# A change to a kernel

A Trainium2 kernel in Tile. Each change is traced through the code before it is run; then its result is given, and at the end why.

## The inputs

From the reference program:

~~~python
kernel_name = 'mk_adaln_ffn_d2_seqx_r4_0cfc04'
~~~

The reference program's inputs, by name, type and shape:

~~~text
x: float32 [128, 64, 512]
cond_2048: float32 [128, 512]
L0_cond_W_ih: float32 [512, 1536]
L0_cond_W_hh: float32 [512, 1536]
L0_cond_b_ih: float32 [1536]
L0_cond_b_hh: float32 [1536]
L0_ffn_weight: float32 [512, 512]
L0_ffn_bias: float32 [512]
L1_cond_b: float32 [512]
L1_ffn_gate_w: float32 [64, 512]
L1_ffn_w_gate: float32 [64, 512, 352]
L1_ffn_w_up: float32 [64, 512, 352]
L1_ffn_w_down: float32 [64, 352, 512]
L1_ffn_sw_gate: float32 [512, 704]
L1_ffn_sw_up: float32 [512, 704]
L1_ffn_sw_down: float32 [704, 512]
~~~

## The kernel

This version passes the check below. Parts that the changes do not touch are left out, as marked.

~~~python
from contextlib import ExitStack, nullcontext
import concourse.bass as bass
import concourse.tile as tile
from concourse import mybir
from concourse.masks import make_identity
from concourse._compat import with_exitstack
F32 = mybir.dt.float32
BF16 = mybir.dt.bfloat16
I32 = mybir.dt.int32
U8 = mybir.dt.uint8
F32R = mybir.dt.float32r
AF = mybir.ActivationFunctionType
ALU = mybir.AluOpType
AX = mybir.AxisListType
PSUM = bass.MemoryType.PSUM
DRAM = bass.MemoryType.DRAM
P = 128
B = 128
T = 64
D = 512
KD = D // P
NE = 64
TOPK = 6
CAP = 64
EI = 352
SI = 704
NT = B * T
NPAD = 64
TW = D + NE
DS = 16
NSL = D // 2 // DS
EPS = 1e-10
def expert_chunks():
    return [(c * P, min(P, EI - c * P)) for c in range((EI + P - 1) // P)]
@with_exitstack
def adaln_ffn_kernel(
    ctx: ExitStack,
    tc: tile.TileContext,
    x: bass.AP,
    xT: bass.AP,
    cond: bass.AP,
    taps: bass.AP,
    w_ih: bass.AP,
    w_hh: bass.AP,
    b_ih: bass.AP,
    b_hh: bass.AP,
    wfT: bass.AP,
    fbias: bass.AP,
# ... lines 49 to 57 left out
):
    nc = tc.nc
    dram = ctx.enter_context(tc.tile_pool(name="dram", bufs=1, space=DRAM))
    x1c = dram.tile([2 * NSL, T, B, DS], F32, name="x1c")
    tab = dram.tile([NT + NPAD, TW], F32, name="tab")
    tzd = dram.tile([2 * NSL, 2, T, DS, T // 2], F32, name="tzd")
    xts = dram.tile([T // 2, P, D], F32, name="xts")
    const = ctx.enter_context(tc.tile_pool(name="const", bufs=1))
    ident = const.tile([P, P], F32, name="ident")
    make_identity(nc, ident)
    before = const.tile([P, P], BF16, name="before")
    nc.gpsimd.memset(before, 1.0)
    nc.gpsimd.affine_select(
        out=before,
        in_=before,
        compare_op=ALU.is_gt,
        fill=0.0,
        base=0,
# ... lines 76 to 78 left out
    ci = const.tile([P, 1], I32, name="ci")
    nc.gpsimd.iota(ci, pattern=[[0, 1]], base=0, channel_multiplier=1)
    c2i = const.tile([P, CAP], I32, name="c2i")
    nc.gpsimd.iota(c2i, pattern=[[2, CAP]], base=0, channel_multiplier=0)
    def load_rows(dst, src):
        return nc.sync.dma_start(out=dst, in_=src.rearrange("(k p) n -> p k n", p=P))
    conv = ExitStack()
    tzs, xcs = [], []
    cb = conv.enter_context(
        tc.tile_pool(name="cb", bufs=1, side="right", reuse_waits="tile")
    ).tile([P, D], F32, name="cb")
    def conv_buffers(i):
        cv = conv.enter_context(
            tc.tile_pool(name=f"cv{i}", bufs=1, side="right", reuse_waits="tile")
        )
        tz = cv.tile([P, 2, 2, DS, T // 2], F32, name=f"tz{i}")
        tzs.append(tz)
        xcs.append(cv.tile([P, B, DS], F32, name=f"xc{i}"))
    def clear(i):
        nc.gpsimd.memset(tzs[i], 0.0)
    NCB = 4
# ... lines 100 to 103 left out
    HALVES = [(0, T // 2), (1, 0)]
    def toeplitz(q):
        for u, s0 in HALVES:
            i = nc.sync.dma_start(
                out=tzd[q, u, s0:],
                in_=bass.AP(
                    taps.tensor,
                    taps.offset + q * DS * 2 * T + s0 + u * T // 2,
                    [[1, T - s0], [2 * T, DS], [1, T // 2]],
                ),
            )
            tc.keep_in_program_order(i)
        nc.sync.dma_start(
            out=x1c[q, :TAIL].rearrange("s (r b) e -> (s r) (b e)", r=8), in_=zrow[: 8 * TAIL, : B * DS // 8]
        )
    def load_toeplitz(sl):
        for hf in range(2):
            for u, s0 in HALVES:
                (nc.sync if sl < NCB else nc.gpsimd).dma_start(
                    out=tzs[sl % NCB][2 * s0 + hf :: 2, hf, u], in_=tzd[2 * sl + hf, u, s0:]
                )
    def load_steps(sl, steps):
        for hf in range(2):
            nc.sync.dma_start(
                out=xcs[sl % NCB][2 * steps.start + hf : 2 * steps.stop : 2],
                in_=x1c[2 * sl + hf, steps],
            )
    TAIL = 2
    def load_piece(sl):
        load_toeplitz(sl)
        load_steps(sl, slice(0, T))
    LAST = 16
    grouped = []
    def conv_group(sl, g, ps):
        ps = ps.rearrange("p (j h t) -> p j h t", j=4, h=2)
        for j in range(4):
            for r in range(2):
                rows = slice(r * B // 2, (r + 1) * B // 2)
                i = nc.tensor.matmul(
                    ps[rows, j].rearrange("p h (u t) -> p h u t", u=2),
                    xcs[sl % NCB][:, rows, g * 4 + j],
                    tzs[sl % NCB][:, :, :, g * 4 + j, :],
                    start=True,
                    stop=True,
                )
        grouped.append(i)
        return ps
    HK = KD // 2
    HD = D // 2
    gis_ = ExitStack()
    ps_gi = gis_.enter_context(tc.tile_pool(name="ps_gi", bufs=1, space=PSUM))
    with (
        tc.tile_pool(name="io0", bufs=3) as io0,
        tc.tile_pool(name="xp", bufs=2) as xpp,
        tc.tile_pool(name="gi", bufs=9) as gip,
        tc.tile_pool(name="gt", bufs=2) as gtp,
        tc.tile_pool(name="el0", bufs=2) as el0,
        tc.tile_pool(name="w0", bufs=1) as w0,
        tc.tile_pool(name="ps_gh", bufs=1, space=PSUM) as ps_gh,
        tc.tile_pool(name="ps_f", bufs=1, space=PSUM) as ps_f,
    ):
        xps, xns = {}, {}
        def load_pair(t, queue=nc.gpsimd):
            xp = xpp.tile([P, 2, KD, B], F32, name="xp")
            queue.dma_start(out=xp, in_=xT[t : t + 2].rearrange("t p k b -> p t k b"))
            xps[t] = xp
        def load_x(t):
            xn = io0.tile([P, D], F32, name="xn")
            (nc.sync if t < 3 else nc.gpsimd).dma_start(out=xn, in_=x[:, t, :])
            xns[t] = xn
        xps[0] = xpp.tile([P, 2, KD, B], F32, name="xp")
        h = el0.tile([P, D], F32, name="h")
        whh = [w0.tile([P, KD, D], F32, name=f"whh{c}") for c in range(3)]
        sgn = w0.tile([P, KD, D], F32R, name="sgn")
        bhn = w0.tile([P, D], F32, name="bhn")
        fb = w0.tile([P, D], F32, name="fb")
        scale = w0.tile([P, 1], F32, name="scale")
        zrow = w0.tile([NPAD, TW], F32, name="zrow")
        ones = w0.tile([P, P], F32, name="ones")
        part = w0.tile([P, T], F32, name="part")
        total = w0.tile([P, 1], F32, name="total")
        half = w0.tile([P, 1], F32, name="half")
        nhalf = w0.tile([P, 1], F32, name="nhalf")
        wi_ = ExitStack()
        wi = wi_.enter_context(tc.tile_pool(name="wi", bufs=1))
        bi = wi.tile([P, 3 * D], F32, name="bi")
        wb = {
            (k, n): wi.tile([P, HK, HD], F32, name=f"w{k}{n}") for k in range(2) for n in range(2)
        }
        wih = {c: wi.tile([P, KD, D], F32, name=f"wih{c}") for c in (1, 2)}
        xc0 = xcs[0].rearrange("p b e -> p (b e)")
        cols = [slice(c * D, (c + 1) * D) for c in range(3)]
        def repeated(dst, row):
            nc.sync.dma_start(out=dst, in_=row.partition_broadcast(P))
        def load_block(k, n):
            load_rows(wb[k, n], w_ih[k * HD : (k + 1) * HD, n * HD : (n + 1) * HD])
        bh = {}
        def load_biases(c):
            repeated(bi[:, cols[c]], b_ih[cols[c]])
            if c != 2:
                bh[c] = el0.tile([P, D], F32, name="r")
                repeated(bh[c], b_hh[cols[c]])
        nc.sync.dma_start(out=xps[0][:, 0, :HK], in_=xT[0, :, :HK])
        load_block(0, 0)
        nc.sync.dma_start(out=xps[0][:, 1], in_=xT[1])
        load_block(0, 1)
        load_block(1, 1)
        load_biases(0)
        nc.sync.dma_start(out=xps[0][:, 0, HK:], in_=xT[0, :, HK:])
        load_block(1, 0)
        for c in (2, 1):
            load_rows(wih[c], w_ih[:, cols[c]])
            load_biases(c)
        nc.sync.dma_start(out=h, in_=cond)
        load_pair(2, nc.sync)
        for c in (0, 2, 1):
            load_rows(whh[c], w_hh[:, cols[c]])
            if c == 0:
                repeated(bhn, b_hh[cols[2]])
        repeated(fb, fbias)
        repeated(cb, cbias)
        nc.gpsimd.memset(zrow, 0.0)
        nc.sync.dma_start(out=tab[NT : NT + NPAD, :], in_=zrow)
        nc.sync.dma_start(out=out[NT : NT + NPAD, :], in_=zrow[:, :D])
        nc.vector.memset(ones, 1.0)
        ps = ps_f.tile([P, D], F32, name="psf")
        for _ in range(7):
            nc.tensor.matmul(ps[:, :P], ones, ones, start=True, stop=True)
        wsum = {}
        def prepare(c):
            if c == 0:
                w11, w12, w21, w22 = (wb[k, n] for k in range(2) for n in range(2))
            else:
                w = wih[c]
                w11, w12 = w[:, :HK, :HD], w[:, :HK, HD:]
                w21, w22 = w[:, HK:, :HD], w[:, HK:, HD:]
            t1, t2, t4 = (wi.tile([P, HK, HD], F32, name=f"t{n}{c}") for n in (1, 2, 4))
            todo = [
                (t1, w12, w11, ALU.subtract),
                (t2, w22, t1, ALU.subtract),
                (w12, w22, w12, ALU.subtract),
                (t4, w21, t2, ALU.subtract),
            ]
            if c in bh:
                b = bi[:, cols[c]]
                todo.insert(3, (b, b, bh[c], ALU.add))
            if c == 0:
                x1, x2, x7, x4 = xsums
                todo = [x1, todo[0], x2, todo[1], x7, *todo[2:4], x4, todo[4]]
            for operands in todo:
                with tc.issue_after(summed[-1].ins) if c == 0 and summed else nullcontext():
                    summed.append(nc.vector.tensor_tensor(*operands))
            wsum[c] = {1: w11, 2: w21, 3: w22, 4: t4, 5: t1, 6: t2, 7: w12}
        gis, last = {}, []
        made, summed, xsums = [], [], []
        def pair_operands(t):
            xp = xps.pop(t)
            x11, x12 = xp[:, 0, :HK], xp[:, 0, HK:]
            x21, x22 = xp[:, 1, :HK], xp[:, 1, HK:]
            s = xpp.tile([P, 3, HK, B], F32, name="xs")
            s1, s2, s4 = s[:, 0], s[:, 1], s[:, 2]
            todo = [
                (s1, x21, x22, ALU.add),
                (s2, s1, x11, ALU.subtract),
                (x21, x11, x21, ALU.subtract),
                (s4, x12, s2, ALU.subtract),
            ]
            if t == 0:
                xsums.extend(todo)
            else:
                for operands in todo:
                    nc.gpsimd.tensor_tensor(*operands)
            return {1: x11, 2: x12, 3: s4, 4: x22, 5: s1, 6: s2, 7: x21}
        class Chunk:
            def __init__(self, t, c, ops):
                self.c, self.ops, self.ws = c, ops, wsum[c]
                self.g = [gip.tile([P, 2, HD], F32, name="gi") for _ in range(2)]
                gis[t, c], gis[t + 1, c] = (g.rearrange("p h d -> p (h d)") for g in self.g)
                self.ps, self.p5 = {}, None
            def product(self, n):
                name, first = {
                    1: ("psx", True),
                    2: ("psx", False),
                    6: ("psy", True),
                    7: ("psw", True),
                    4: ("psw", False),
                    5: ("psz", True),
                    3: ("psz", False),
                }[n]
                if first:
                    self.ps[name] = ps_gi.tile([P, D], F32, name=name)[:, :HD]
                ps = self.ps[name]
                for k in range(HK):
                    i = nc.tensor.matmul(
                        ps,
                        self.ops[n][:, k, :],
                        self.ws[n][:, k, :],
                        start=(first and k == 0),
                        stop=(k == HK - 1),
                        skip_group_check=not first,
                    )
                made.append(i)
                g0, g1 = self.g
                add = nc.vector.tensor_add
                both = ps.unsqueeze(1).to_broadcast([P, 2, HD])
                b = bi[:, cols[self.c]].rearrange("p (h d) -> p h d", h=2)
                if n == 1:
                    self.p1 = gtp.tile([P, 2, HD], F32, name="p1")
                    add(self.p1, both, b)
                elif n == 6:
                    self.u2 = gtp.tile([P, 2, HD], F32, name="u2")
                    add(self.u2, both, self.p1)
                elif n == 7:
                    self.u3 = gtp.tile([P, HD], F32, name="u3")
                    add(self.u3, ps, self.u2[:, 1])
                    if self.p5 is not None:
                        add(g1[:, 1], self.p5, self.u3)
                elif n == 5 and "psw" not in self.ps:
                    self.p5 = ps
                elif n == 5:
                    add(g1[:, 1], ps, self.u3)
                elif n == 2:
                    add(g0[:, 0], ps, b[:, 0])
                elif n == 4:
                    add(g1[:, 0], ps, self.u2[:, 0])
                elif n == 3:
                    add(g0[:, 1], ps, self.u2[:, 1])
        def input_gates():
            prev = None
            for t in range(0, T, 2):
                ops = pair_operands(t)
                for c in (0, 2, 1):
                    if t == 0:
                        prepare(c)
                    cur = Chunk(t, c, ops)
                    for n in (1, 6, 7, 3, 2, 4, 5) if prev else (1, 5, 6, 7, 2, 4):
                        which = prev if n == 3 else cur
                        if which:
                            with tc.issue_after(made[-1].ins) if t == 0 and made else nullcontext():
                                which.product(n)
                            yield
                    prev = cur
            prev.product(3)
            yield
        def turned_up(src):
            ps = ps_f.tile([P, D], F32, name="psf").rearrange("p (k b) -> p k b", k=KD)
            for k in range(KD):
                nc.tensor.transpose(ps[:, k, :], src[:, k * P : (k + 1) * P], ident)
            return ps
        def transposed(src):
            ps = turned_up(src)
            hT = el0.tile([P, KD, B], F32, name="hT")
            nc.scalar.copy(hT, ps)
            return hT
        def parts(hT):
            hi = el0.tile([P, KD, B], F32R, name="hhi")
            nc.scalar.copy(hi, hT)
            lo = el0.tile([P, KD, B], F32R, name="hlo")
            nc.vector.tensor_sub(lo, hT, hi)
            return hi, lo
        def ffn(t, pieces):
            xn = xns.pop(t)
            nc.gpsimd.tensor_add(xn, xn, fb)
            ps = ps_f.tile([P, D], F32, name="psf")
            for i, piece in enumerate(pieces):
                for k in range(KD):
                    nc.tensor.matmul(
                        ps,
                        piece[:, k, :],
                        sgn[:, k, :],
                        start=(i == 0 and k == 0),
                        stop=(i == 1 and k == KD - 1),
                    )
            if t < T - TAIL:
                x1 = io0.tile([P, D], F32, name="x1")
            else:
                x1 = last[0][:, t - (T - TAIL)]
            nc.vector.scalar_tensor_tensor(x1, ps, scale, xn, ALU.mult, ALU.add)
            if t < T - TAIL:
                nc.sync.dma_start(
                    out=x1c[:, T - 1 - t, :, :].rearrange("q b e -> b q e"),
                    in_=x1.rearrange("b (q e) -> b q e", e=DS),
                )
            if t == T - 1 - TAIL:
                for sl in range(2):
                    load_steps(sl, slice(0, LAST))
                for sl in range(2, NCB):
                    load_piece(sl)
            (nc.gpsimd if t >= T - TAIL else nc.sync).dma_start(out=out_t[t], in_=x1)
            if t == T - 1 - LAST:
                for sl in range(2):
                    load_toeplitz(sl)
                    load_steps(sl, slice(LAST, T))
        stream = input_gates()
        load_x(0)
        for _ in range(24):
            next(stream)
        hT = transposed(h)
        wf = xc0[:, : KD * D].rearrange("p (k o) -> p k o", k=KD)
        load_rows(wf, wfT)
        wfl = wf.rearrange("p k o -> p (k o)")
        nc.vector.tensor_reduce(
            part, wfl.rearrange("p (a c) -> p a c", a=T), AX.X, ALU.add, apply_absolute_value=True
        )
        nc.vector.tensor_reduce(total, part, AX.X, ALU.add)
        ps_s = ps_f.tile([P, D], F32, name="psf")
        nc.tensor.matmul(ps_s[:, 0:1], ones, total, start=True, stop=True)
        nc.vector.tensor_scalar(scale, ps_s[:, 0:1], 1.0 / (D * D), None, ALU.mult)
        nc.vector.tensor_scalar(half, scale, EPS, 0.5, ALU.add, ALU.mult)
        nc.vector.tensor_scalar(nhalf, half, -1.0, None, ALU.mult)
        for k in range(KD):
            neg = el0.tile([P, D], F32, name="r")
            nc.vector.tensor_scalar(neg, wf[:, k, :], nhalf, None, ALU.is_lt)
            nc.vector.scalar_tensor_tensor(sgn[:, k, :], wf[:, k, :], half, neg, ALU.is_gt, ALU.subtract)
        for t in range(T):
            if t + 1 < T:
                load_x(t + 1)
            if t % 2 == 0 and 4 <= t + 4 < T:
                load_pair(t + 4)
            if t == 1:
                clear(0)
                clear(1)
            if 2 <= t < 2 * NSL + 2:
                toeplitz(t - 2)
            if t == T - TAIL:
# ... lines 429 to 432 left out
                tail = conv.enter_context(
                    tc.tile_pool(name="tail", bufs=1, side="right", reuse_waits="tile")
                )
                xl = tail.tile([P, TAIL, D], F32, name="xl")
                tap = tail.tile([P, TAIL, D], F32, name="tap")
# ... lines 438 to 441 left out
            for c in (0, 2, 1):
                ps = ps_gh.tile([P, D], F32, name=f"psgh{c}")
                for k in range(KD):
                    nc.tensor.matmul(
                        ps, hT[:, k, :], whh[c][:, k, :], start=(k == 0), stop=(k == KD - 1)
                    )
                ps_g.append(ps)
            ps_r, ps_n, ps_z = ps_g
            r = el0.tile([P, D], F32, name="r")
            nc.vector.tensor_add(r, ps_r, gis.pop((t, 0)))
            nc.scalar.activation(r, r, AF.Sigmoid)
            n = el0.tile([P, D], F32, name="n")
# ... lines 454 to 457 left out
            z = el0.tile([P, D], F32, name="z")
            nc.vector.tensor_add(z, ps_z, gis.pop((t, 1)))
            nc.scalar.activation(z, z, AF.Sigmoid)
            h_new = el0.tile([P, D], F32, name="h")
            nc.vector.tensor_sub(h_new, h, n)
            nc.vector.tensor_mul(h_new, h_new, z)
            nc.vector.tensor_add(h_new, h_new, n)
            if t > 0:
                ffn(t - 1, pieces)
            for _ in range(11 - t % 2):
                next(stream, None)
            h = h_new
            if t < T - 1:
                hT = transposed(h)
                pieces = parts(hT)
        early = [
            conv_group(0, g, ps_gi.tile([P, D], F32, name=f"ps{n}")) for g, n in enumerate("xyw")
        ]
        with tc.issue_after(grouped[-1].ins):
            turned = turned_up(h)
        early.append(conv_group(0, 3, ps_gi.tile([P, D], F32, name="psz")))
        pieces = parts(turned)
        with tc.issue_after(grouped[-1].ins):
            ffn(T - 1, pieces)
    TH = T // 2
    cum = ctx.enter_context(tc.tile_pool(name="cum", bufs=1)).tile([P, T, NE], U8, name="cum")
    first = ExitStack()
    hids = []
    for h_ in (1, 0):
        hids.insert(
            0,
            first.enter_context(tc.tile_pool(name=f"hid{h_}", bufs=1)).tile(
# ... lines 490 to 492 left out
    def hid(t):
        return hids[t // TH][:, t % TH, :]
    xl, tap = last
    def tail_products():
        nc.vector.tensor_mul(tap[:, 1], tap[:, 1], xl[:, 0])
        nc.vector.tensor_tensor(
            xl, xl, tap[:, 0].unsqueeze(1).to_broadcast([P, TAIL, D]), ALU.mult
        )
        nc.vector.tensor_add(xl[:, 1], xl[:, 1], tap[:, 1])
    copy = conv.enter_context(tc.tile_pool(name="copy", bufs=1)).tile([P, 4, 2 * DS], F32, name="copy")
    def store_first(d, rows=None):
        for t in range(4):
            nc.gpsimd.dma_start(
                out=tab_t[t, :, d], in_=hid(t)[:, d] if rows is None else rows[:, t]
            )
    cb_h = cb.rearrange("p (q h d) -> p q h d", h=2, d=DS)
    with tc.tile_pool(name="ps_c", bufs=4, space=PSUM) as ps_c:
        for sl in range(NSL):
# ... lines 511 to 515 left out
            for g in range(DS // 4):
                if early:
                    ps = early.pop(0)
                else:
                    ps = conv_group(sl, g, ps_c.tile([P, D], F32, name="psc"))
                d = slice(g * 4, g * 4 + 4)
                for th in range(2):
                    nc.vector.tensor_tensor(
# ... lines 524 to 526 left out
                        ps[:, :, :, th * TH : (th + 1) * TH].rearrange("p j h t -> p t h j"),
                        cb_h[:, sl, :, d].unsqueeze(1).to_broadcast([P, TH, 2, 4]),
                        ALU.add,
                    )
            if sl >= NCB:
                if sl == NCB:
                    tail_products()
                d = slice(0 if sl == NCB else 2 * DS * sl, 2 * DS * (sl + 1))
                nc.vector.tensor_add(
                    hids[1][:, TH - TAIL :, d], hids[1][:, TH - TAIL :, d], xl[:, :, d]
                )
            if sl == NSL - 1:
                nc.scalar.copy(copy, hids[0][:, :4, D - 2 * DS :])
                store_first(slice(D - 2 * DS, D), copy)
    conv.close()
    gis_.close()
    w1 = ctx.enter_context(tc.tile_pool(name="w1", bufs=1, side="right", reuse_waits="tile"))
    sh = ctx.enter_context(tc.tile_pool(name="sh", bufs=1, side="right"))
    shu = ctx.enter_context(tc.tile_pool(name="shu", bufs=2, side="right"))
    ps_gu = ctx.enter_context(tc.tile_pool(name="ps_gu", bufs=1, space=PSUM))
    ps_y = ctx.enter_context(tc.tile_pool(name="ps_y", bufs=2, space=PSUM))
    full = SI // P
    rest = SI - full * P
    swd = w1.tile([P, full, D], F32, name="swd")
    st4 = w1.tile([P, HK, full * P], F32, name="st4")
    st2 = w1.tile([P, HK, full * P], F32, name="st2")
    st1 = w1.tile([P, HK, full * P], F32, name="st1")
    gw = w1.tile([P, KD, NE], F32, name="gw")
    load_rows(gw, gateT)
    swr = w1.tile([P, KD, 2, rest], F32, name="swr")
    load_rows(swr[:, :, 0, :], sw_gate[:, full * P :])
    load_rows(swr[:, :, 1, :], sw_up[:, full * P :])
    swg = w1.tile([P, KD, full * P], F32, name="swg")
    load_rows(swg, sw_gate[:, : full * P])
    swu = w1.tile([P, KD, full * P], F32, name="swu")
    loaded = load_rows(swu, sw_up[:, : full * P])
    swdr = w1.tile([P, D], F32, name="swdr")
    sws = {1: swg[:, :HK], 2: swg[:, HK:], 3: swu[:, HK:], 4: st4, 5: st1, 6: st2, 7: swu[:, :HK]}
    def prepare_shared(c):
        w11, w12, w21, w22, t4, t1, t2 = (
            w[:, :, c * P : (c + 1) * P]
            for w in (sws[1], sws[7], sws[2], sws[3], st4, st1, st2)
        )
        nc.vector.tensor_sub(t1, w12, w11)
        nc.vector.tensor_sub(t2, w22, t1)
        nc.vector.tensor_sub(w12, w22, w12)
        return nc.vector.tensor_sub(t4, w21, t2)
    NB = 4
    marks = []
    products = []
    def behind(instructions, when=True):
        return tc.issue_after(instructions[-1].ins) if when and instructions else nullcontext()
    NI = T // NB
    QT = NB // 2 * P
    xrows = {}
    def rows_of(i):
        if i in xrows:
            return xrows[i]
        return hids[i * NB // TH][:, i * NB % TH : i * NB % TH + NB, :]
    def winograd(n, accs, lhs, rhs, k0=0):
        name = {1: "x", 2: "x", 6: "y", 7: "w", 4: "w", 5: "z", 3: "z"}[n]
        first = n in (1, 6, 7, 5)
        if first:
            accs[name] = (
                ps_y.tile([P, D], F32, name="y")
                if n == 6
                else ps_gu.tile([P, D], F32, name=f"ps{name}")
            )[:, :QT]
        ps = accs[name]
        for k in range(HK):
            r = rhs(k)
            i = nc.tensor.matmul(
                ps.rearrange("p (j b) -> p j b", b=P) if len(r.shape) == 3 else ps,
                lhs(k),
                r,
                start=(first and k == 0),
                stop=(k == HK - 1),
                skip_group_check=not first,
            )
        products.append(i)
        return ps
    add, mul = nc.vector.tensor_add, nc.vector.tensor_mul
    class Block:
        def __init__(self, c, ops, aT):
            self.c, self.ops, self.aT, self.accs = c, ops, aT[:, c], {}
        def product(self, n):
            ps = winograd(
                n,
                self.accs,
                lambda k: sws[n][:, k, self.c * P : (self.c + 1) * P],
                lambda k: self.ops[n][:, k],
            )
            one, two = self.aT[:, :QT], self.aT[:, QT:]
            if n == 1:
                self.u2 = shu.tile([P, QT], F32, name="u2")
                nc.scalar.copy(self.u2, ps)
            elif n == 6:
                add(self.u2, self.u2, ps)
            elif n == 7:
                self.u3 = sh.tile([P, QT], F32, name="u3")
                add(self.u3, ps, self.u2)
            elif n == 5:
                add(two, ps, self.u3)
                mul(two, two, self.g2)
            elif n == 2:
                self.g1 = sh.tile([P, QT], F32, name="g1")
                nc.scalar.activation(self.g1, ps, AF.Silu)
            elif n == 4:
                self.g2 = sh.tile([P, QT], F32, name="g2")
                add(self.g2, ps, self.u2)
                nc.scalar.activation(self.g2, self.g2, AF.Silu)
            elif n == 3:
                add(one, ps, self.u2)
                mul(one, one, self.g1)
    PLAIN = 2
    sds = {}
    def prepare_down():
        t = sh.tile([P, 3 * D], F32, name="space")
        t1, t2, t4 = (
            t[:, n * D : (n + 1) * D].rearrange("p (k d) -> p k d", k=HK) for n in range(3)
        )
        w11, w12 = swd[:, :HK, :HD], swd[:, :HK, HD:]
        w21, w22 = swd[:, HK : 2 * HK, :HD], swd[:, HK : 2 * HK, HD:]
        nc.vector.tensor_sub(t1, w12, w11)
        nc.vector.tensor_sub(t2, w22, t1)
        nc.vector.tensor_sub(w12, w22, w12)
        nc.vector.tensor_sub(t4, w21, t2)
        sds.update({1: w11, 2: w21, 3: w22, 4: t4, 5: t1, 6: t2, 7: w12})
    class Down:
        def __init__(self, p, aT, aTr, space):
            self.p, self.aT, self.aTr, self.accs = p, aT, aTr, {}
            self.steps = [slice(p * QT + j * P, p * QT + (j + 1) * P) for j in range(2)]
            s1, s2 = (
                space[:, (6 + n) * QT : (7 + n) * QT].rearrange("p (k b) -> p k b", k=HK)
                for n in range(2)
            )
            x11, x12 = (aT[:, h_ * HK : (h_ + 1) * HK, self.steps[0]] for h_ in range(2))
            x21, x22 = (aT[:, h_ * HK : (h_ + 1) * HK, self.steps[1]] for h_ in range(2))
            add(s1, x21, x22)
            nc.vector.tensor_sub(s2, s1, x11)
# ... lines 667 to 669 left out
        def last_sum(self):
            s4 = sh.tile([P, QT], F32, name="g1").rearrange("p (k b) -> p k b", k=HK)
            nc.vector.tensor_sub(s4, self.x12, self.ops[6])
            self.ops[3] = s4
        def product(self, n):
            ps = winograd(
                n, self.accs, lambda k: self.ops[n][:, k], lambda k: sds[n][:, k]
            )
            if n == 1:
                self.u2 = shu.tile([P, QT], F32, name="u2")
                nc.scalar.copy(self.u2, ps)
                add(self.u2, self.u2, self.accs["y"])
            elif n == 7:
                self.u3 = sh.tile([P, QT], F32, name="u3")
                add(self.u3, ps, self.u2)
            elif n == 5:
                self.v = sh.tile([P, QT], F32, name="g2")
                add(self.v, ps, self.u3)
        def block(self, name):
            if name == "v":
                self.accs["v"] = ps_y.tile([P, D], F32, name="y")[:, :QT]
            j, half_ = self.places[name]
            nc.tensor.matmul(
                self.accs[name],
                self.aT[:, full - 1, self.steps[j]],
                swd[:, full - 1, half_ * HD : (half_ + 1) * HD],
                start=(name == "v"),
                stop=False,
                skip_group_check=name != "v",
            )
        places = {"x": (0, 0), "v": (1, 1), "z": (0, 1), "w": (1, 0)}
        def finish(self, rows, sums):
            for name in ("x", "v", "z", "w"):
                j, half_ = self.places[name]
                part = slice(j * rest, (j + 1) * rest)
                nc.tensor.matmul(
                    self.accs[name],
                    self.aTr[part, self.p],
                    swdr[part, half_ * HD : (half_ + 1) * HD],
                    start=False,
                    stop=True,
                    skip_group_check=name != "v",
                )
            for name, more in (("x", None), ("v", self.v), ("z", self.u2), ("w", self.u2)):
                j, half_ = self.places[name]
                cols = slice(half_ * HD, (half_ + 1) * HD)
                dst = rows[:, 2 * self.p + j, cols]
                if sums is not None:
                    old = sums[:, 2 * self.p + j, cols]
                    if more is not None:
                        add(old, old, more)
                    add(old, self.accs[name], old)
                elif more is None:
                    nc.scalar.copy(dst, self.accs[name])
                else:
                    add(dst, self.accs[name], more)
    def sums_space(i):
        if i < PLAIN:
            return sh.tile([P, 3 * D], F32, name="space")
        if i < NI // 2:
            return rows_of(i - 2).rearrange("p j d -> p (j d)")
        return esp.tile([P, 4 * D], F32, name="es")
    def shared(i, sums=None):
        rows = rows_of(i).rearrange("p j (k b) -> p k j b", k=KD)
        x11, x12 = rows[:, :HK, :2], rows[:, HK:, :2]
        x21, x22 = rows[:, :HK, 2:], rows[:, HK:, 2:]
        space = sums_space(i)
        s = space[:, : 3 * D].rearrange("p (n k j b) -> p n k j b", n=3, k=HK, j=2)
        s1, s2, s4 = s[:, 0], s[:, 1], s[:, 2]
        with behind(marks, i == 0):
            nc.vector.tensor_add(s1, x21, x22)
        marks.append(nc.vector.tensor_sub(s2, s1, x11))
        if i == PLAIN:
            prepare_down()
        gu = ps_y.tile([P, D], F32, name="y")
        for k in range(KD):
            nc.tensor.matmul(
                gu.rearrange("p (j b) -> p j b", b=P),
                swr[:, k].rearrange("p w n -> p (w n)"),
# ... lines 749 to 752 left out
        aTr = sh.tile([P, 2, P], F32, name="aTr")
        for p in range(2):
            sg = sh.tile([P, QT], F32, name=f"g{p + 1}")
            nc.scalar.activation(sg[rest:], gu[:rest, p * QT : (p + 1) * QT], AF.Silu)
            with behind(marks, i == 0):
                for j in range(2):
                    nc.vector.tensor_mul(
# ... lines 760 to 767 left out
        aT = sh.tile([P, full, NB * P], F32, name="aT")
        prev = None
        for c in range(full):
            cur = Block(c, ops, aT)
            for n in (1, 6, 7, 3, 2, 4, 5):
                which = prev if n == 3 else cur
                if which:
                    with behind(products, i == 0 and c < 2):
                        which.product(n)
                    yield
# ... lines 778 to 784 left out
        if i < PLAIN:
            for p in range(2):
                ys = [
                    ps_y.tile([P, D], F32, name="y")
                    if p == 0
                    else ps_gu.tile([P, D], F32, name=f"ps{'wz'[j]}")
                    for j in range(2)
                ]
                for cs in (range(full - 1), range(full - 1, full)):
                    for j in range(2):
                        for c in cs:
                            nc.tensor.matmul(
                                ys[j],
                                aT[:, c, p * QT + j * P : p * QT + (j + 1) * P],
# ... lines 799 to 803 left out
                for j in range(2):
                    part = slice(j * rest, (j + 1) * rest)
                    nc.tensor.matmul(ys[j], aTr[part, p], swdr[part], start=False, stop=True)
                for j in range(2):
                    nc.scalar.copy(hid(i * NB + 2 * p + j), ys[j])
        else:
            for p in range(2):
                down = after
# ... lines 812 to 827 left out
                down.finish(rows_of(i), sums)
                if sums is not None:
                    for t in range(i * NB + 2 * p, i * NB + 2 * p + 2):
                        nc.sync.dma_start(out=out_t[t], in_=sums[:, t % NB])
                yield
    PIECES = 7 * full + 9
    def add_shared(i):
        for t in range(i * NB, i * NB + NB):
            nc.gpsimd.dma_start(out=out_t[t], in_=rows_of(i)[:, t % NB], accum_op=ALU.add)
    with (
        tc.tile_pool(name="sm", bufs=1) as sm,
        tc.tile_pool(name="ps_t1", bufs=2, space=PSUM) as ps_t1,
        tc.tile_pool(name="ps_l", bufs=1, space=PSUM) as ps_l,
    ):
        def turn(t):
            if t in (2, 3):
                ps = ps_y.tile([P, D], F32, name="y")
            else:
                ps = ps_t1.tile([P, D], F32, name="pst1")
            ps = ps.rearrange("p (k b) -> p k b", k=KD)
            for k in range(KD):
                last = nc.tensor.transpose(ps[:, k, :], hid(t)[:, k * P : (k + 1) * P], ident)
            return ps, last
        def route(i, turned={}):
            for j in range(NB):
                t = i * NB + j
                ps = turned[t] if t in turned else turn(t)[0]
                with behind(marks, t in turned):
                    copied = nc.vector.tensor_copy(hid(t).rearrange("p (k b) -> p k b", k=KD), ps)
                if t == NB - 1:
                    marks.append(copied)
                if t >= TH:
                    nc.sync.dma_start(out=xts[t - TH], in_=hid(t))
                yield
            lg = ps_l.tile([P, 2, P], F32, name="lg")
            for k in range(KD):
                for h_ in range(2):
                    nc.tensor.matmul(
                        lg[h_ * NE : (h_ + 1) * NE],
                        gw[:, k, :],
# ... lines 868 to 871 left out
            ls = sh.tile([P, QT], F32, name="g2").rearrange("p (j b) -> p j b", j=2)
            nc.scalar.copy(ls, lg)
            yield
            lgT = ps_l.tile([P, 2, P], F32, name="lg")
            for j in range(2):
                nc.tensor.transpose(lgT[:, j], ls[:, j, :], ident)
            lgT = lgT.rearrange("p j (h e) -> p (j h) e", h=2)
            nmax = sm.tile([P, NB], F32, name="nmax")
            nc.vector.tensor_reduce(nmax, lgT, AX.X, ALU.max)
            sc = sm.tile([P, NB, NE + 2], F32, name="sc")
            nc.gpsimd.memset(sc[:, :, NE:], -1.0)
            scn = sc[:, :, :NE]
            nc.vector.tensor_tensor(
                scn, lgT, nmax.unsqueeze(2).to_broadcast([P, NB, NE]), ALU.subtract
            )
            nc.scalar.activation(scn, scn, AF.Exp)
            ssum = sm.tile([P, NB], F32, name="ssum")
            nc.vector.tensor_reduce(ssum, scn, AX.X, ALU.add)
            nc.vector.reciprocal(ssum, ssum)
            nc.vector.tensor_tensor(
                scn, scn, ssum.unsqueeze(2).to_broadcast([P, NB, NE]), ALU.mult
            )
            yield
            top = sm.tile([P, NB, 8], F32, name="top")
            rep = sm.tile([P, NB, NE + 2], F32, name="rep")
            order = [(i * NB + j, 2 * (j % 2) + j // 2) for j in range(NB)]
            for t, r in order:
                nc.sync.dma_start(out=tab_t[t, :, D:], in_=sc[:, r, :NE])
                nc.vector.max(top[:, r], sc[:, r, :NE])
            nc.vector.memset(top[:, :, TOPK:], -1.0)
            for t, r in order:
                nc.vector.match_replace(rep[:, r], top[:, r], sc[:, r], -5.0)
                if t == 0:
                    nc.vector.tensor_scalar(cum[:, t, :], rep[:, r, :NE], -5.0, None, ALU.is_equal)
                else:
                    nc.vector.scalar_tensor_tensor(
                        cum[:, t, :], rep[:, r, :NE], -5.0, cum[:, t - 1, :], ALU.is_equal, ALU.add
                    )
            yield
        def put_rows(i):
            if i < NI:
                with tc.issue_after(loaded.ins):
                    for t in range(i * NB, i * NB + NB):
                        (nc.gpsimd if i == 1 else nc.sync).dma_start(
                            out=tab_t[t, :, :D], in_=hid(t)
                        )
# ... lines 918 to 935 left out
            def routing():
                if i == 0:
                    yield from ahead
                for r in (2 * i + 1, 2 * i + 2):
                    if r < NI:
                        yield from route(r, second if r == 1 else {})
# ... lines 942 to 952 left out
    slots = ctx.enter_context(tc.tile_pool(name="slots", bufs=1, reuse_waits="tile"))
    xrp = []
    def row_buffer(side):
        xrp.append(
            ctx.enter_context(
                tc.tile_pool(name=f"xr{len(xrp)}", bufs=1, side=side, reuse_waits="tile")
            )
        )
    def load_xrows(i):
        if i < NI:
            xrows[i] = xrp[i % 2].tile([P, NB, D], F32, name="xr")
            nc.sync.dma_start(
                out=xrows[i], in_=xts[i * NB - TH : (i + 1) * NB - TH].rearrange("t p d -> p t d")
            )
    row_buffer("left")
    load_xrows(NI // 2)
    esp = ctx.enter_context(tc.tile_pool(name="es", bufs=1, reuse_waits="tile"))
    wexs = []
    def expert_buffers(side):
        wexs.append(
            ctx.enter_context(
                tc.tile_pool(name=f"wex{len(wexs)}", bufs=1, side=side, reuse_waits="tile")
            )
        )
# ... lines 977 to 982 left out
    def load_gate_up(q):
        if q < NE // 2:
            for e in (2 * q, 2 * q + 1):
                wg = wexs[e % 4].tile([P, KD, EI], F32, name="wg")
                load_rows(wg, w_gate[e])
                wu = wexs[e % 4].tile([P, KD, EI], F32, name="wu")
                load_rows(wu, w_up[e])
                weights[e] = [wg, wu]
    def load_down(q):
        if q < NE // 2:
            for e in (2 * q, 2 * q + 1):
                wd = wexs[e % 4].tile([P, len(ech), D], F32, name="wd")
                load_rows(wd[:, :efull, :], w_down[e, : efull * P, :])
                nc.sync.dma_start(out=wd[:n_last, efull, :], in_=w_down[e, efull * P :, :])
                weights[e].append(wd)
# ... lines 998 to 1002 left out
    NPAIR = NE // 2
    QB = 7
    NB_ = (NPAIR + QB - 1) // QB
    W = T + 3
    idxp = slots.tile([P, NPAIR], I32, name="idxp")
    idxo = slots.tile([CAP, NPAIR], I32, name="idxo")
    with (
        tc.tile_pool(name="cnt", bufs=1, reuse_waits="tile") as cn,
        tc.tile_pool(name="oh", bufs=2, reuse_waits="tile") as ohp,
        tc.tile_pool(name="le", bufs=2, reuse_waits="tile") as lep,
        tc.tile_pool(name="ps_b", bufs=1, space=PSUM) as ps_bp,
        tc.tile_pool(name="ps_n", bufs=2, space=PSUM) as ps_n,
    ):
        def span(g):
            return g * QB, min(QB, NPAIR - g * QB)
        def count_slots():
            bf = cn.tile([P, 1], F32, name="bf")
            nc.vector.tensor_copy(bf, ci)
            cf = cn.tile([P, 1], F32, name="cf")
            nc.vector.tensor_copy(cf, bf)
            nc.vector.tensor_scalar(cf[CAP:], cf[CAP:], float(CAP), None, ALU.subtract)
            c2 = cn.tile([P, CAP], BF16, name="c2")
            nc.vector.tensor_copy(c2, c2i)
            nrow = cn.tile([P, NE], BF16, name="nrow")
            nc.vector.tensor_copy(nrow, cum[:, T - 1, :])
            ps_b = ps_bp.tile([P, NE], F32, name="psb")
            nc.tensor.matmul(ps_b, before, nrow, start=True, stop=True)
            carry = cn.tile([P, NE], BF16, name="carry")
            nc.vector.tensor_scalar(carry, ps_b, float(CAP + 1), None, ALU.min)
            shift = cn.tile([P, NE], F32, name="shift")
            nc.vector.scalar_tensor_tensor(shift, carry, -2.0, nrow, ALU.mult, ALU.subtract)
            shiftb = cn.tile([P, NE], BF16, name="shiftb")
            nc.vector.tensor_scalar(shiftb, shift, 1.0, None, ALU.add)
            pos = cn.tile([P, W, NE], BF16, name="pos")
# ... lines 1037 to 1043 left out
            cnt = cn.tile([P, NPAIR], F32, name="cnt")
            row = cn.tile([P, NPAIR], F32, name="row")
            one = cn.tile([P, NPAIR], F32, name="one")
            def mark(g):
# ... lines 1048 to 1050 left out
                far = ohp.tile([P, 2 * QB, CAP], BF16, name="far")
# ... lines 1052 to 1057 left out
                inrow = ohp.tile([P, 2 * QB, CAP], BF16, name="inrow")
# ... lines 1059 to 1068 left out
            for g in range(NB_):
                q0, nq = span(g)
                inrow = marks.pop(g)
                found = ps_n.tile([P, QB, W], F32, name="found")
# ... lines 1073 to 1081 left out
                thr = lep.tile([P, QB], F32, name="thr")
# ... lines 1083 to 1085 left out
                le = lep.tile([P, QB, T], F32, name="le")
# ... lines 1087 to 1099 left out
            past = cn.tile([P, 1], F32, name="past")
# ... lines 1101 to 1114 left out
    gat = ctx.enter_context(tc.tile_pool(name="gat", bufs=3, reuse_waits="tile"))
    ex = ctx.enter_context(tc.tile_pool(name="ex", bufs=2, reuse_waits="tile"))
    ps_e = ctx.enter_context(tc.tile_pool(name="ps_e", bufs=1, space=PSUM))
    def gather(q):
        rows = gat.tile([P, TW], F32, name="rows")
        nc.gpsimd.indirect_dma_start(
            out=rows,
            out_offset=None,
            in_=tab,
            in_offset=bass.IndirectOffsetOnAxis(ap=idxp[:, q : q + 1], axis=0),
        )
        return rows
    halves = [slice(j * CAP, (j + 1) * CAP) for j in range(2)]
    gathered = {0: gather(0), 1: gather(1)}
    class Pair:
        def __init__(self, q):
            self.q = q
        def inputs(self):
# ... lines 1133 to 1135 left out
            self.rw = ex.tile([P, 1], F32, name="rw")
# ... lines 1137 to 1140 left out
            ps = ps_e.tile([P, D], F32, name="py").rearrange("p (k b) -> p k b", k=KD)
            for k in range(KD):
                nc.tensor.transpose(ps[:, k, :], rows[:, k * P : (k + 1) * P], ident)
            self.xeT = ex.tile([P, KD, P], F32, name="xeT")
            nc.vector.tensor_copy(self.xeT, ps)
        def gate_up(self):
# ... lines 1147 to 1149 left out
            pg = ps_e.tile([P, EI], F32, name="pg")
            pu = ps_e.tile([P, EI], F32, name="pu")
# ... lines 1152 to 1161 left out
            self.a = a = ex.tile([P, EI], F32, name="a")
            nc.scalar.activation(a, pg, AF.Silu)
            nc.vector.scalar_tensor_tensor(a, a, self.rw, pu, ALU.mult, ALU.mult)
        def turn(self):
            load_gate_up(self.q + 2)
            ps = ps_e.tile([P, D], F32, name="py").rearrange("p (k b) -> p k b", k=KD)
            for c, (i0, n) in enumerate(ech):
                nc.tensor.transpose(ps[:n, c, :], self.a[:, i0 : i0 + n], ident)
            self.aeT = aeT = ex.tile([P, len(ech), P], F32, name="aeT")
            nc.vector.tensor_copy(aeT[:, :efull, :], ps[:, :efull, :])
            nc.vector.tensor_copy(aeT[:n_last, efull, :], ps[:n_last, efull, :])
        def down(self):
            q = self.q
            py = ps_e.tile([P, D], F32, name="py")
# ... lines 1176 to 1185 left out
            ys = ex.tile([P, D], F32, name="ys")
# ... lines 1187 to 1197 left out
    EPIECES = 3 * NPAIR + 1
# ... lines 1199 to 1215 left out
    SPREAD = 23
    slot = due = 0
    for i in range(NI // 2 + 1, NI):
        n = i - NI // 2 - 1
        sums = None
        if i == NI - 1:
            sums = xrp[(i + 1) % 2].tile([P, NB, D], F32, name="xr")
# ... lines 1223 to 1233 left out
def kernel(**inputs):
# ... lines 1235 to 1237 left out
    def arr(a):
        return np.ascontiguousarray(np.asarray(a))
# ... lines 1240 to 1243 left out
    ins = {
        "x": arr(x),
        "xT": arr(x.transpose(1, 2, 0).reshape(T, KD, P, B).transpose(0, 2, 1, 3)),
        "cond": arr(cond),
        "taps": taps,
        "w_ih": arr(inputs["L0_cond_W_ih"]),
# ... lines 1250 to 1265 left out
    for name, a in ins.items():
        arrays[f"in_{name}_dram"] = a
        args.append(
            nc.dram_tensor(
# ... lines 1270 to 1272 left out
    args.append(nc.dram_tensor("out_0_dram", (NT + NPAD, D), F32, kind="ExternalOutput").ap())
# ... lines 1274 to 1278 left out
~~~

## The check

Each version is built for the chip and then run in the instruction-level simulator with its race detector on. The run must end, and the outputs must be finite and agree with the reference within bounds. A version can fail by a data race, a semaphore race, a deadlock, NaN or inf, wrong values, a read of memory that it has not written, or a refusal by the build. The simulator fills memory that was never written with NaN and refuses most reads of bytes that still belong to an earlier tile. Tile gives a tile its slot at its first write; tiles of one tag take their slots in the order in which the code first writes them, while other ready work may be reordered; a deadlock over slots is found when the kernel is built.

## Change 1, to the kernel above

~~~diff
--- before.py
+++ after.py
@@ -200,16 +200,18 @@
         bh = {}
         def load_biases(c):
             repeated(bi[:, cols[c]], b_ih[cols[c]])
-            if c != 2:
+            if c == 1:
                 bh[c] = el0.tile([P, D], F32, name="r")
                 repeated(bh[c], b_hh[cols[c]])
-        nc.sync.dma_start(out=xps[0][:, 0, :HK], in_=xT[0, :, :HK])
+        brow = w0.tile([2, D], F32, name="brow")
+        nc.scalar.dma_start(out=xps[0][:, 0, :HK], in_=xT[0, :, :HK])
         load_block(0, 0)
-        nc.sync.dma_start(out=xps[0][:, 1], in_=xT[1])
+        for n, row in enumerate((b_ih, b_hh)):
+            nc.scalar.dma_start(out=brow[n : n + 1], in_=row[cols[0]].unsqueeze(0))
+        nc.scalar.dma_start(out=xps[0][:, 1], in_=xT[1])
         load_block(0, 1)
         load_block(1, 1)
-        load_biases(0)
-        nc.sync.dma_start(out=xps[0][:, 0, HK:], in_=xT[0, :, HK:])
+        nc.scalar.dma_start(out=xps[0][:, 0, HK:], in_=xT[0, :, HK:])
         load_block(1, 0)
         for c in (2, 1):
             load_rows(wih[c], w_ih[:, cols[c]])
@@ -246,14 +248,18 @@
             ]
             if c in bh:
                 b = bi[:, cols[c]]
-                todo.insert(3, (b, b, bh[c], ALU.add))
+                todo.append((b, b, bh[c], ALU.add))
             if c == 0:
                 x1, x2, x7, x4 = xsums
-                todo = [x1, todo[0], x2, todo[1], x7, *todo[2:4], x4, todo[4]]
+                todo = [x1, todo[0], x2, todo[1], x7, todo[2], x4, todo[3]]
             for operands in todo:
                 with tc.issue_after(summed[-1].ins) if c == 0 and summed else nullcontext():
                     summed.append(nc.vector.tensor_tensor(*operands))
             wsum[c] = {1: w11, 2: w21, 3: w22, 4: t4, 5: t1, 6: t2, 7: w12}
+        def first_biases():
+            ps = ps_f.tile([P, D], F32, name="psf")
+            made.append(nc.tensor.matmul(ps, ones[:2], brow, start=True, stop=True))
+            nc.scalar.copy(bi[:, cols[0]], ps)
         gis, last = {}, []
         made, summed, xsums = [], [], []
         def pair_operands(t):
@@ -303,6 +309,9 @@
                         skip_group_check=not first,
                     )
                 made.append(i)
+                if len(made) == 1:
+                    with tc.issue_after(made[-1].ins):
+                        first_biases()
                 g0, g1 = self.g
                 add = nc.vector.tensor_add
                 both = ps.unsqueeze(1).to_broadcast([P, 2, HD])
@@ -402,19 +411,20 @@
         wf = xc0[:, : KD * D].rearrange("p (k o) -> p k o", k=KD)
         load_rows(wf, wfT)
         wfl = wf.rearrange("p k o -> p (k o)")
-        nc.vector.tensor_reduce(
-            part, wfl.rearrange("p (a c) -> p a c", a=T), AX.X, ALU.add, apply_absolute_value=True
-        )
-        nc.vector.tensor_reduce(total, part, AX.X, ALU.add)
-        ps_s = ps_f.tile([P, D], F32, name="psf")
-        nc.tensor.matmul(ps_s[:, 0:1], ones, total, start=True, stop=True)
-        nc.vector.tensor_scalar(scale, ps_s[:, 0:1], 1.0 / (D * D), None, ALU.mult)
-        nc.vector.tensor_scalar(half, scale, EPS, 0.5, ALU.add, ALU.mult)
-        nc.vector.tensor_scalar(nhalf, half, -1.0, None, ALU.mult)
-        for k in range(KD):
-            neg = el0.tile([P, D], F32, name="r")
-            nc.vector.tensor_scalar(neg, wf[:, k, :], nhalf, None, ALU.is_lt)
-            nc.vector.scalar_tensor_tensor(sgn[:, k, :], wf[:, k, :], half, neg, ALU.is_gt, ALU.subtract)
+        def ternary():
+            nc.vector.tensor_reduce(
+                part, wfl.rearrange("p (a c) -> p a c", a=T), AX.X, ALU.add, apply_absolute_value=True
+            )
+            nc.vector.tensor_reduce(total, part, AX.X, ALU.add)
+            ps_s = ps_f.tile([P, D], F32, name="psf")
+            nc.tensor.matmul(ps_s[:, 0:1], ones, total, start=True, stop=True)
+            nc.vector.tensor_scalar(scale, ps_s[:, 0:1], 1.0 / (D * D), None, ALU.mult)
+            nc.vector.tensor_scalar(half, scale, EPS, 0.5, ALU.add, ALU.mult)
+            nc.vector.tensor_scalar(nhalf, half, -1.0, None, ALU.mult)
+            for k in range(KD):
+                neg = el0.tile([P, D], F32, name="r")
+                nc.vector.tensor_scalar(neg, wf[:, k, :], nhalf, None, ALU.is_lt)
+                nc.vector.scalar_tensor_tensor(sgn[:, k, :], wf[:, k, :], half, neg, ALU.is_gt, ALU.subtract)
         for t in range(T):
             if t + 1 < T:
                 load_x(t + 1)
@@ -464,6 +474,8 @@
             nc.vector.tensor_add(h_new, h_new, n)
             if t > 0:
                 ffn(t - 1, pieces)
+            else:
+                ternary()
             for _ in range(11 - t % 2):
                 next(stream, None)
             h = h_new
~~~

### Trace

1. Hunks in order.
   - `load_biases` takes a `bh` tile only for c == 1, so tag `r` of `el0` loses one tile.
   - A new tile `brow` [2, D] F32 goes in `w0`, filled by two `nc.scalar` DMAs from `b_ih` and `b_hh`.
   - The three `xps[0]` loads move from sync to scalar, and `load_biases(0)` goes.
   - `prepare` appends the bias add instead of inserting it at 3, and the c == 0 list has 8 entries instead of 9.
   - New `first_biases`: a `psf` tile, a matmul of `ones[:2]` by `brow`, and a ScalarE copy to `bi[:, cols[0]]`. It is called in `product` when `len(made) == 1`.
   - The sign and scale work becomes `ternary()`, called at t == 0 after `h_new`.

2. Does anything still need `load_biases(0)`? The remaining calls are `for c in (2, 1)`, which fill `bi` columns 512–1535. Columns 0–511 now have one writer, `nc.scalar.copy(bi[:, cols[0]], ps)`. The readers for c = 0 are `add(self.p1, both, b)` at n == 1 and `add(g0[:, 0], ps, b[:, 0])` at n == 2. In the first product the order is: two matmuls, `made.append(i)`, length 1, `first_biases()`, and only then the `n == 1` branch. The writer is therefore traced before both readers, and Tile orders ScalarE before VectorE by the tracked RAW dependency.

3. How often does `first_biases` run? It appends its own matmul, so `made` has length 2 on return; the second product makes it 3. The test holds once. `made` is bound by `made, summed, xsums = [], [], []` before the first `next(stream)`, and the closure looks it up late. No name is missing.

4. Are the values right? out[p, d] = 1·brow[0, d] + 1·brow[1, d], which is `b_ih + b_hh` on all 128 partitions. Formerly gate 0 had `b + bh[0]`, the same sum. Gate 1 still has `bh[1]`; gate 2 still has only `b_ih`, with `bhn` loaded separately. The operands are F32, as in the code's other `ones` matmul. The sum agrees to rounding.

5. Legality of the matmul: stationary [2, 128], moving [2, 512], both from SBUF partition 0, output [128, 512] F32, exactly one 2 KiB bank. `start=True, stop=True` clears only that bank's bits. The copy out is ScalarE reading PSUM in fp32 into SBUF, which is allowed. `ones` is written by `nc.vector.memset(ones, 1.0)` before the warm-up. `brow[0:1]` and `brow[1:2]` are each filled over all 512 columns from `row[cols[0]].unsqueeze(0)`, shape [1, 512]; both rows that the matmul reads have a writer.

6. PSUM count: `ps_gi` has x, y, w, z, four banks; `ps_gh` has three; `ps_f` has one. Eight, unchanged. The `psf` sequence with bufs=1 is: warm-up, bias, transpose of `h`, then `ps_s` at t = 0, then the transpose of the new h. The bias matmul follows product 1 through `tc.issue_after(made[-1].ins)`, and product 1 needs only `x11`, `w11` and `psx`. It never needs `psf`, so there is no cycle. The Trainium skill warns of concurrent different row tiles in one bank; here the stationary operands of the warm-up and the K=2 matmul, `ones` and `ones[:2]`, both start at partition 0, so they are not different row tiles, and the next `psf` writer waits for the ScalarE copy to release the slot.

7. Could the TensorE chain block itself? Product 5 issues behind `made[-1]`, the bias matmul, which waits for the two `brow` DMAs. Those sit second and third on the scalar queue, in front of any ScalarE compute that waits for TensorE. Product 2 writes `psx` with `start=False` after the read into `p1`; that read waits for the ScalarE copy, which waits for the bias matmul, which is earlier. The chain only runs forward.

8. DMAs from ACT are HWDGE and plain copies, so they are legal. They write `xps[0][:, 0, :HK]`, `[:, 1]` and `[:, 0, HK:]`, which together cover all of `xp` as before. Issue order across sync and scalar carries no completion order, but each consumer waits on the tracked writes of the region that it reads.

9. `prepare(0)`: the list is x1, t1, x2, t2, x7, w12, x4, t4. t2 reads t1 earlier in the list; `w12 = w22 - w12` follows t1's read of the old w12; t4 reads t2. x7 overwrites `x21` after x1 read it, and x4 reads s2 after x2. Right. With c = 1, the appended bias add comes after four unrelated subtractions and before any product of that chunk, so it still precedes its readers.

10. Tag `r`, two slots: `bh[1]`, r of t = 0, four `neg` tiles, then r of t = 1. `bh[1]` is read in `prepare(1)`, within the first 24 steps (c = 0 has 6, c = 2 has 7, so it runs at step 14). The r of t = 0 ends its printed life at the gates; lines 454 to 457 are left out, but they stand before `h_new` and so before `ternary`. The `neg` tiles alternate, each freed by its `sgn` write. No tile waits for a later one.

11. Is `sgn` or `scale` read too early after the move? At t = 0 the branch is `else: ternary()`, and `ffn(0, pieces)` runs first at t = 1. `ternary` is thus traced before any reader. `wf` lies in `xcs[0]`: `clear(0)` at t = 1 touches `tzs[0]` only, and the first `load_steps` into `xcs[0]` comes near the end. The middle trips do not change, nor does t = 63.

12. Space: `brow` costs 2048 bytes per partition. Lines 100 to 103 and 429 to 432 are left out. If two conv buffers are open in the early phase, the printed sizes give: const 1056, cb 2048, conv 32768, io0 12288, xp and xs 14336, gi 18432, gt 10240, el0 28672 (seven tags), w0 40064, wi 49152. The sum is 209056. With `brow` it is 211104, under about 212,800 (about 208 KiB), leaving about 1,700. Four open conv buffers would add another 32768 and would already have overflowed the passing kernel, so two is the consistent reading. The margin is thin, and it rests partly on unseen lines.

13. Does a `w0` tile made after `wi` opened break the stack? Tag `z` of `el0` is also first requested after `wi` opens, from a pool opened earlier, so pool sizes do not close at that point.

14. Weighing: no fault was met. The riskiest new access is the read of `bi[:, cols[0]]` by VectorE, closed by `first_biases()` standing before the `n == 1` branch; second is the 2 KiB of space, which fits by the sum. The forecast is that the version passes, with space as the residual risk.

Verdict before the run: it passes the check (chance of passing: 86 in 100).

### Result

The version passed the check.

## Why change 1 passed

A near version read memory that it had not written, or went out of bounds:

~~~text
RuntimeError: Attempt to read data for sbuf tensor bi_135 (id: 30) accessed memory that's uninitialized
~~~

From that version to this one:

~~~diff
--- before.py
+++ after.py
@@ -310,4 +310,7 @@
                     )
                 made.append(i)
+                if len(made) == 1:
+                    with tc.issue_after(made[-1].ins):
+                        first_biases()
                 g0, g1 = self.g
                 add = nc.vector.tensor_add
@@ -348,7 +351,4 @@
                             with tc.issue_after(made[-1].ins) if t == 0 and made else nullcontext():
                                 which.product(n)
-                            if len(made) == 1:
-                                with tc.issue_after(made[-1].ins):
-                                    first_biases()
                             yield
                     prev = cur
~~~

The delicate place is gate 0's bias. With `load_biases(0)` gone, `bi[:, cols[0]]` has one printed writer, `nc.scalar.copy(bi[:, cols[0]], ps)` in `first_biases`. Its first reader is in the very first product: at n == 1, `add(self.p1, both, b)`.

In this version `if len(made) == 1:` stands inside `product`, straight after `made.append(i)` and before the `n == 1` branch. The copy is therefore traced before the add, and the read depends on a write that Tile has recorded. Every product appends to `made` before the test, so the test holds only once.

The near version made the same call after `which.product(n)` had returned. By then the add had been traced with no writer of those columns before it. Tile could at most hold the later copy behind that read, never the reverse. The run stopped on uninitialized memory in `bi_135`. The message names the tensor but neither the column range nor the instruction; that the add of the c = 0 chunk is the reader follows from the code order, since the other columns are filled by `load_biases(2)` and `load_biases(1)`.

The deciding rule is that Tile takes dependencies from the order in which the code issues accesses. The differing lines and the message bear it out.

On a chip. No chip run of this version is shown, and a pass in the simulator leaves that open.

The trace in hindsight. Step 2 decided it: it placed `first_biases()` between `made.append(i)` and the `n == 1` branch, and step 14 named the same read as the riskiest. The recount agrees: 6 + 7 products put `prepare(1)` at step 14; PSUM is 4 + 3 + 1 banks; the space sum is 209056, then 211104 with `brow`, leaving about 1,700 bytes of about 212,800.

Step 12 rested on left-out lines for two open conv buffers, and step 13 inferred from tag `z` that a later `w0` tile is accepted. The pass settles that this version fits and builds, though not the exact margin. Step 10 also crossed left-out lines for the last use of `r`.

To carry over. When a whole-tile load under Tile is replaced by a computed fill called from inside a pipeline, check that the fill's call stands before the first statement that reads those columns, within the same step and not merely beside it.
